# A change to a kernel

A Trainium2 kernel in raw Bass. Each change is traced through the code before it is run; then its result is given, and at the end why.

## The inputs

The reference program's inputs, by name, type and shape:

~~~text
x: float32 [50000, 96]
src: int32 [50000]
dst: int32 [50000]
edge_attr_32: float32 [50000, 32]
L0_gnn_W: float32 [96, 96]
L0_gnn_b: float32 [96]
L1_gnn_W1_msg: float32 [96, 96]
L1_gnn_W1_edge: float32 [32, 96]
L1_gnn_W1_root: float32 [96, 96]
L1_gnn_b1: float32 [96]
L1_gnn_W2_msg: float32 [96, 96]
L1_gnn_W2_edge: float32 [32, 96]
L1_gnn_W2_root: float32 [96, 96]
L1_gnn_b2: float32 [96]
L2_gnn_W: float32 [96, 96]
L2_gnn_b: float32 [96]
L3_gnn_W: float32 [96, 96]
L3_gnn_att_src: float32 [96]
L3_gnn_att_dst: float32 [96]
L3_gnn_bias: float32 [96]
~~~

## The kernel

This version passes the check below. Parts that the changes do not touch are left out, as marked.

~~~python
import numpy as np
import concourse.bass as bass
from concourse import mybir
from contextlib import ExitStack
F32 = mybir.dt.float32
I32 = mybir.dt.int32
F16 = mybir.dt.float16
ALU = mybir.AluOpType
ACT = mybir.ActivationFunctionType
D = 96
DE = 32
Q = 8
# ... lines 13 to 15 left out
LATE = 43
K = 391
KP = K + K % 2
NP = 128 * K
EP = NP
NCH = (K + Q - 1) // Q
FIX = K
TR = EP + 128
YW = D + 2
# ... lines 25 to 44 left out
def tiles(c):
    return min(Q, K - c * Q) if c < NCH else 1
def cols(c):
    first = c * Q if c < NCH else FIX
    return slice(first, first + tiles(c))
def rows(table, c):
    if c < NCH:
        return table[0:EP, :].rearrange("(p k) d -> p k d", p=128)[:, cols(c), :]
    return table[EP:TR, :].rearrange("(p k) d -> p k d", k=1)
STARTS = [b * Q for b in range(NCH - 1)] + [NCH * Q - 8, NCH * Q - 4, NCH * Q - 2, K, K + 1]
NL = len(STARTS) - 2
def width(c):
    return STARTS[c + 1] - STARTS[c]
def span(c):
    return slice(STARTS[c], STARTS[c + 1])
# ... lines 60 to 65 left out
def place(G, c):
    slot, first = STARTS[c] // Q % G.shape[1], STARTS[c] % Q
# ... lines 68 to 71 left out
    def __init__(self, k, name, slots, first=0):
        self.first = first
# ... lines 74 to 85 left out
def select_head(dve, k, F, tile, w):
    dve.tensor_scalar(F[:, 0, 0:w], F[:, 0, 0:w], k.head_early[:, 0:1], None, ALU.mult)
    dve.drain()
    for c in range(NCH - 1, NL):
        for q in range(width(c)):
            at = STARTS[c] + q
# ... lines 92 to 100 left out
    for first, last in zip(firsts, lasts):
# ... lines 102 to 133 left out
def segment_kernel(nc, x, src_k, dst_ext, dst_before, starts, edge_k, W0, b0, W1m, W1e, W1r, b1, W2m, W2e, W2r, b2,
                   Wg, bg, Wa, att, ba, out):
    ctx = ExitStack()
    with ctx:
        def sb(name, shape, dt=F32):
            return ctx.enter_context(nc.sbuf_tensor(name, shape, dt))
        def sem(name):
            return ctx.enter_context(nc.semaphore(name))
        dram = lambda name, shape: nc.dram_tensor(name, shape, F32).ap()
        xs = dram("xs", (NP, YW))
        t1, r1 = dram("t1", (TR, D)), dram("r1", (TR, D))
        t2, r2 = dram("t2", (TR, D)), dram("r2", (TR, D))
        t3 = dram("t3", (TR, 2 * D))
        t4 = dram("t4", (TR, D + 2))
        h0, h1, h2, h3 = (dram(f"h{i}", (128 * LATE_COL, w)) for i, w in enumerate((YW, D, 2 * D, YW)))
        h1b = dram("h1b", (128 * LATE_COL, D))
        xraw = dram("xraw", (128 * RAW * Q, D))
        k = Kept()
        k.sem = sem
        first, second, third, fourth, fifth = (ctx.enter_context(Stage(nc)) for _ in range(5))
        k.ident = sb("ident", [128, 128])
        k.before = sb("before", [128, 128])
        k.iota_lo = sb("iota_lo", [128, KP], F16)
        k.iota_hi = sb("iota_hi", [128, 128], F16)
        k.pid = sb("pid", [128, 1])
        k.pid_k = sb("pid_k", [128, 1])
        k.eps = sb("eps", [128, 1])
        k.msg_eps = sb("msg_eps", [128, 1])
        k.src = sb("src", [128, K], I32)
        k.nidx = sb("nidx", [128, K + 1], I32)
        k.dstf = sb("dstf", [128, K])
        k.next_same = sb("next_same", [128, K])
        k.dead = sb("dead", [128, K])
        k.lastok = sb("lastok", [128, K])
        k.cont = sb("cont", [128, K])
        k.restart = sb("restart", [128, K])
        k.carry_from = sb("carry_from", [128, 128])
        k.carry_into = sb("carry_into", [128, 128])
        k.through = sb("through", [D, 128])
        k.has_dead = sb("has_dead", [128, 1])
        k.no_carry = sb("no_carry", [128, 1])
        k.hrow = sb("hrow", [128, 1], I32)
        k.head_early = sb("head_early", [128, 1])
        k.raw_factor = sb("raw_factor", [128, RAW * Q])
        k.dst_in = sem("dst_in")
# ... lines 179 to 185 stand in the diff
        second.close()
        layer1(nc, k, fourth, third, "b", t2, r2, h1b, edge_k, W2e, (t3,), None)
        k.own = sb("own", [128, K + 1, 2])
        third.close()
        layer2(nc, k, fifth, fourth, t3, h2, t4, Wg, bg, Wa, att, ba)
        fourth.close()
        layer3(nc, k, fifth, t4, h3, out)
def numbering(nc, k, stage, src_k, dst_ext, x, xraw):
    EXACT = 3
    ctx = ExitStack()
    with ctx:
        def sb(name, shape, dt=F32):
            return ctx.enter_context(nc.sbuf_tensor("nu_" + name, shape, dt))
        def ps(name):
            return ctx.enter_context(nc.psum_tensor("nu_" + name, [128, 512], F32))
        def sem(name):
            return stage.sem("nu_" + name)
        dcur = sb("dcur", [128, K], I32)
        dnext = sb("dnext", [128, K], I32)
        last = sb("last", [128, K])
        lasti = sb("lasti", [128, K], I32)
        upto = sb("upto", [128, K])
        lasts = sb("lasts", [128, K])
        offs = sb("offs", [128, 1])
        g = sb("g", [128, K])
        hi = sb("hi", [128, K])
        lo = sb("lo", [128, K])
        t = sb("t", [128, K])
        ti = sb("ti", [128, K], I32)
        amount = sb("amount", [128, 2, K], I32)
        moving = sb("moving", [128, K], I32)
        moved = sb("moved", [128, BITS, K], I32)
        from_lo = sb("from_lo", [128, K])
        hot_lo = sb("hot_lo", [128, 2, Q, KP], F16)
        hot_hi = sb("hot_hi", [128, 2, Q, 128], F16)
        half_all = sb("half_all", [128, 1])
        nid = sb("nid", [128, K])
        summed = sb("summed", [128, K])
# ... lines 224 to 228 left out
        psC, psU, psO = ps("psC"), ps("psU"), ps("psO")
# ... lines 230 to 249 left out
        block = ctx.enter_context(nc.Block())
# ... lines 251 to 299 left out
        def _(dve):
# ... lines 301 to 345 left out
            for c in range(NCH):
# ... lines 347 to 351 left out
                n = tiles(c)
                dve.tensor_tensor(hot_hi[:, c % 2, 0:n, :], k.iota_hi[:, :].unsqueeze(1).to_broadcast([128, n, 128]),
                                  hi[:, cols(c)].unsqueeze(2).to_broadcast([128, n, 128]), ALU.is_equal)\
# ... lines 355 to 360 left out
            dve.tensor_tensor_scan(summed[:, :], psC[:, 0:K], g[:, :], 0.0, ALU.add, ALU.max)
# ... lines 362 to 367 left out
            dve.tensor_copy(fp[:, :], psO[:, 1:2])
            dve.drain()
            dve.scalar_tensor_tensor(zero_nodes[:, :], summed[:, :], fp[:, 0:1], nid[:, :],
                                     ALU.add, ALU.add).then_inc(listed, 1)
            dve.wait_ge(windows, 16)
            for b in reversed(range(BITS)):
                step = 1 << b
                dve.copy_predicated(E[:, step:K][:, ::-1], moved[:, b, step:K][:, ::-1], E[:, 0:K - step][:, ::-1])
                dve.drain()
            dve.copy_predicated(E[:, :], lasti[:, :], k.dstf[:, :])
            dve.drain()
            dve.tensor_copy(k.nidx[:, 0:K], E[:, :])
            dve.tensor_copy(k.nidx[:, FIX:FIX + 1], k.dstf[:, 0:1])
        @block.scalar
        def _(act):
            act.wait_ge(consts, 7)
            act.wait_ge(keyed, 1)
            for c in range(NCH):
                if c >= 2:
                    act.wait_ge(tallied, c - 1)
                for q in range(EXACT, tiles(c)):
                    made = act.activation(hot_lo[:, c % 2, q, :], k.iota_lo[:, :], ACT.Sign,
                                          bias=from_lo[:, c * Q + q:c * Q + q + 1])
                made.then_inc(upto_ready, 1)
        @block.tensor
        def _(pe):
            pe.wait_ge(consts, 7)
            pe.wait_ge(totals, 1)
            pe.matmul(psO[:, 0:1], k.before[:, :], upto[:, K - 1:K], start=True, stop=True).then_inc(offsets, 1)
            for c in range(NCH):
                pe.wait_ge(hot_ready, c + 1)
                for q in range(EXACT):
                    pe.matmul(psC[:, 0:KP], hot_hi[:, c % 2, q, :], hot_lo[:, c % 2, q, :],
                              start=c + q == 0, stop=c == NCH - 1 and q == EXACT - 1)
                pe.wait_ge(upto_ready, c + 1)
                for q in range(EXACT, tiles(c)):
                    done = pe.matmul(psU[:, 0:KP], hot_hi[:, c % 2, q, :], hot_lo[:, c % 2, q, :],
                                     start=c == 0 and q == EXACT, stop=c == NCH - 1 and q == tiles(c) - 1)
# ... lines 406 to 412 stand in the diff
    YRING = 4
    HELD_BACK = 36
    TILES = RAW * Q
    GROUPS = TILES // HOT
    LOOKS = 3
    ctx = ExitStack()
    with ctx:
        def sb(name, shape, dt=F32):
            return ctx.enter_context(nc.sbuf_tensor("en_" + name, shape, dt))
        def ps(name, banks=1):
            return ctx.enter_context(nc.psum_tensor("en_" + name, [128, banks * 512], F32))
        def sem(name):
            return stage.sem("en_" + name)
        dprev = sb("dprev", [128, 1], I32)
        ends = sb("ends", [128, 2, 128], I32)
        f = sb("f", [128, K + 1])
        s_hi = sb("s_hi", [128, K])
        s_from = sb("s_from", [128, K])
        hi = sb("hi", [128, K + 1])
        lo = sb("lo", [128, K + 1])
        t = sb("t", [128, K + 1])
        ti = sb("ti", [128, K + 1], I32)
        dcol = sb("dcol", [128, 1])
        late_dead = sb("late_dead", [128, 1])
        late_junk = sb("late_junk", [128, K - LATE_COL])
        pid_1 = sb("pid_1", [128, 1])
        after = sb("after", [128, 128])
# ... lines 440 to 446 stand in the diff
        picked = sb("picked", [128, LOOKS, KP], F16)
        table = sb("table", [128, 2, 2, KP], F16)
        low_bits = sb("low_bits", [128, K], I32)
        y = sb("y", [128, YRING, Q, YW])
        spare = k.O[:, HELD_BACK * Q:LATE * Q, :].rearrange("p a b -> p (a b)")
        turned_hi = k.O[:, LATE * Q:K, :].rearrange("p a b -> p (a b)")[:, 0:TILES * 64].bitcast(F16)
        halves = lambda at, n: spare[:, at // 2:(at + n) // 2].bitcast(F16)
        width = 2 * HOT * KP
        hots = lambda c: min(HOT, K - c * HOT) if c < NHOT else 1
        hot_at = lambda c: c * HOT if c < NHOT else FIX
        hot_s_lo = halves(0, width).rearrange("p (u q j) -> p u q j", u=2, q=HOT)
        hot_lo = halves(width, width).rearrange("p (u q j) -> p u q j", u=2, q=HOT)
        hot_s_hi, hot_hi, hot_hi_p = (
            halves(2 * width + i * 2 * HOT * 128, 2 * HOT * 128).rearrange("p (u q j) -> p u q j", u=2, q=HOT)
            for i in range(3))
# ... lines 462 to 468 stand in the diff
        s_signs = sem("s_signs")
        s_hot = sem("s_hot")
        s_tallied = sem("s_tallied")
        hot = sem("hot")
        weighted_p = sem("weighted_p")
        weighted_lo = sem("weighted_lo")
        tallied = sem("tallied")
        ident_ready = sem("ident_ready")
        src_turned = sem("src_turned")
        src_copied = sem("src_copied")
        tabled = sem("tabled")
        spread = sem("spread")
        looked = sem("looked")
        raw_rooted = sem("raw_rooted")
        floored = sem("floored")
        rooted = sem("rooted")
        placed_rows = sem("placed_rows")
        x_in = [sem(f"x_in{u}") for u in range(YRING)]
        scaled = sem("scaled")
# ... lines 488 to 500 stand in the diff
                    sp.wait_ge(x_out[u], 16 * (c // YRING))
                sp.dma_start(y[:, u, 0:tiles(c), 0:D], rows(x, c)).then_inc(x_in[u], 16)
            for c in range(YRING - 1):
                load(c)
            for c in range(NCH):
                sp.wait_ge(scaled, c + 1)
                sp.wait_ge(headed, c + 1)
                sp.dma_start(rows(xs, c), y[:, c % YRING, 0:tiles(c), :]).then_inc(x_out[c % YRING], 16)
                if c + YRING - 1 < NCH:
                    load(c + YRING - 1)
            for u in range(YRING):
                sp.wait_ge(x_out[u], 16 * rounds(NCH, u, YRING))
        @block.gpsimd
        def _(pool):
            pool.memset(after[:, :], 1.0).then_inc(consts, 1)
            pool.wait_ge(consts, 1)
            pool.affine_select(out=after[:, :], in_=after[:, :], compare_op=ALU.is_gt, fill=0.0,
                               base=0, pattern=[[-1, 128]], channel_multiplier=1).then_inc(consts, 1)
            for c in range(LATE):
                if c >= RING:
                    pool.wait_ge(placed[c % RING], 128 * (c // RING))
                if c == HELD_BACK:
                    pool.wait_ge(s_tallied, NHOT)
                    pool.wait_ge(tallied, NHOT + 1)
                for q in range(tiles(c)):
                    at = cols(c).start + q
                    pool.indirect_dma_start(k.O[:, at, :], None, x,
                                            bass.IndirectOffsetOnAxis(k.nidx[:, at:at + 1], 0))\
                        .then_inc(placed[c % RING], 16)
        @block.vector
        def _(dve):
            dve.tensor_copy(ident_16[:, :], k.ident[:, :]).then_inc(ident_ready, 1)
            dve.memset(table[:, :, :, :], 0.0)
            dve.tensor_copy(psI[:, 0:KP // 2], k.iota_lo[:, :].bitcast(F32))
            dve.tensor_copy(psI[:, KP // 2:KP // 2 + 64], k.iota_hi[:, :].bitcast(F32))
            dve.tensor_copy(f[:, 0:K], k.src[:, :])
            dve.drain()
            split(dve, f[:, 0:K], s_hi[:, :], lo[:, 0:K], t[:, 0:K], ti[:, 0:K])
# ... lines 539 to 545 stand in the diff
            dve.memset(k.cont[:, 0:1], 0.0)
            dve.drain()
            dve.tensor_copy(t[:, 1:K], k.cont[:, 1:K])
            dve.tensor_copy(t[:, 0:1], k.no_carry[:, :])
            dve.drain()
            dve.tensor_tensor_scan(f[:, 0:K], t[:, 0:K], t[:, 0:K], 1.0, ALU.mult, ALU.mult)
            dve.tensor_scalar(k.no_carry[:, :], k.no_carry[:, :], -1.0, BIG, ALU.add, ALU.mult)
            dve.drain()
            dve.tensor_scalar(t[:, 0:K], k.next_same[:, :], -1.0, 1.0, ALU.mult, ALU.add)
            dve.tensor_scalar(k.restart[:, :], k.cont[:, :], -1.0, BIG, ALU.add, ALU.mult)
            dve.drain()
            dve.tensor_tensor(k.dead[:, :], f[:, 0:K], t[:, 0:K], ALU.mult)
            dve.drain()
            dve.tensor_tensor(k.lastok[:, :], t[:, 0:K], k.dead[:, :], ALU.subtract)
            dve.scalar_tensor_tensor(hi[:, 0:K], k.dead[:, :], 1.0, k.iota_lo[:, 0:K], ALU.mult, ALU.mult,
                                     accum_out=dcol[:, :])
            dve.scalar_tensor_tensor(lo[:, 0:K], k.dead[:, :], 1.0, k.dead[:, :], ALU.mult, ALU.mult,
                                     accum_out=k.has_dead[:, :])
            dve.scalar_tensor_tensor(late_junk[:, :], k.dead[:, LATE_COL:K], 1.0, k.dead[:, LATE_COL:K],
                                     ALU.mult, ALU.mult, accum_out=late_dead[:, :])
            dve.tensor_scalar(row[:, :], k.dead[:, :], -1.0, 1.0, ALU.mult, ALU.add)
            dve.drain()
            dve.tensor_scalar(k.head_early[:, :], late_dead[:, :], -1.0, 1.0, ALU.mult, ALU.add)
            dve.drain()
            dve.tensor_tensor(dcol[:, :], dcol[:, :], k.head_early[:, :], ALU.mult)
            dve.tensor_scalar(pid_1[:, :], k.pid[:, :], 1.0, None, ALU.add)
            dve.tensor_copy(f[:, :], k.nidx[:, :])
            dve.drain()
            split(dve, f[:, :], hi[:, :], lo[:, :], t[:, :], ti[:, :])
            dve.drain()
            dve.scalar_tensor_tensor(hi[:, 0:K], hi[:, 0:K], 1.0, row[:, :], ALU.add, ALU.mult)
            dve.scalar_tensor_tensor(hi[:, FIX:FIX + 1], hi[:, FIX:FIX + 1], 1.0, k.has_dead[:, :],
                                     ALU.add, ALU.mult)
            dve.drain()
            dve.tensor_scalar(hi[:, :], hi[:, :], -1.0, None, ALU.add)
            dve.drain()
            for c in range(NHOT + 1):
                u, n = c % 2, hots(c)
                at = slice(hot_at(c), hot_at(c) + n)
                alike = lambda keys: (iota_hi.unsqueeze(1).to_broadcast([128, n, 128]),
                                      keys[:, at].unsqueeze(2).to_broadcast([128, n, 128]), ALU.is_equal)
# ... lines 587 to 594 left out
                    weight = float(c * HOT + q + 1) if c < NHOT else pid_1[:, 0:1]
                    made = dve.tensor_scalar(hot_lo[:, u, q, :], iota_lo, lo[:, at.start + q:at.start + q + 1],
                                             weight, ALU.is_equal, ALU.mult)
                made.then_inc(weighted_lo, 1)
            def write_table(i, values):
                dve.tensor_copy(ti[:, 0:K], values)
                dve.drain()
                dve.tensor_scalar(low_bits[:, :], ti[:, 0:K], 255, None, ALU.bitwise_and)
                dve.drain()
                dve.tensor_copy(table[:, i, 1, 0:K], low_bits[:, :])
                dve.tensor_tensor(table[:, i, 0, 0:K], values, low_bits[:, :], ALU.subtract).then_inc(tabled, 1)
            def look(n):
                i, tile = n // TILES, n % TILES
                dve.wait_ge(spread, n + 1)
                dve.scalar_tensor_tensor(picked[:, n % LOOKS, 0:K], k.iota_lo[:, 0:K], s_lo[:, tile:tile + 1], psL[n % 2][:, 0:K],
                                         ALU.is_equal, ALU.mult, accum_out=found[:, i, tile:tile + 1])\
                   .then_inc(looked, 1)
            dve.memset(y[:, :, :, COUNT:COUNT + 1], 1.0)
            dve.scalar_tensor_tensor(k.hrow[:, :], k.pid[:, :], float(LATE_COL), dcol[:, :], ALU.mult, ALU.add)
            dve.scalar_tensor_tensor(k.carry_from[:, :], ends[:, 0, :], k.dstf[:, K - 1:K], k.before[:, :],
                                     ALU.is_equal, ALU.mult)
            dve.scalar_tensor_tensor(k.carry_into[:, :], ends[:, 1, :], k.dstf[:, 0:1], after[:, :],
                                     ALU.is_equal, ALU.mult)
            dve.memset(shifted[:, 0:1], 0.0)
            dve.tensor_tensor(shifted[:, 1:128], ends[0:D, 1, 0:127], ends[0:D, 0, 1:128], ALU.is_equal)
            dve.tensor_tensor(k.through[:, :], ends[0:D, 0, :], ends[0:D, 1, :], ALU.is_equal)
            dve.drain()
            dve.tensor_tensor(k.through[:, :], k.through[:, :], shifted[:, :], ALU.mult)
            dve.drain()
            dve.tensor_scalar(k.through[:, :], k.through[:, :], -1.0, BIG, ALU.add, ALU.mult)
            dve.wait_ge(s_tallied, NHOT)
            dve.tensor_copy(t[:, 0:K], psS[:, 0:K])
            dve.drain()
            dve.tensor_tensor(inv_out[:, 1:K], t[:, 1:K], t[:, 0:K - 1], ALU.subtract)
            dve.tensor_tensor(inv_out[:, 0:1], t[:, 0:1], t[:, K - 1:K], ALU.add)
            dve.drain()
            dve.tensor_scalar(s_hi[:, :], inv_out[:, :], 0.5, 1.0, ALU.mult, ALU.max).then_inc(floored, 1)
            dve.drain()
# ... lines 633 to 639 stand in the diff
            dve.tensor_tensor(t[:, 0:K], t[:, 0:K], psA[:, 0:K], ALU.mult)
            dve.drain()
            dve.tensor_scalar(t[:, 0:K], t[:, 0:K], WHOLE, None, ALU.add)
            dve.drain()
            dve.tensor_scalar(t[:, 0:K], t[:, 0:K], -WHOLE, None, ALU.add)
            dve.drain()
            dve.tensor_scalar(t[:, 0:K], t[:, 0:K], float(K), -1.0, ALU.mult, ALU.add)
            dve.drain()
            dve.tensor_tensor(row[:, :], t[:, 0:K], psB[:, 0:K], ALU.add).then_inc(placed_rows, 1)
            dve.drain()
            write_table(1, row[:, :])
            for c in range(NCH):
                u, n = c % YRING, tiles(c)
                dve.wait_ge(x_in[u], 16 * (c // YRING + 1))
                dve.tensor_tensor(y[:, u, 0:n, 0:D], y[:, u, 0:n, 0:D],
                                  factor[:, cols(c)].unsqueeze(2).to_broadcast([128, n, D]),
                                  ALU.mult).then_inc(scaled, 1)
# ... lines 657 to 666 stand in the diff
        @block.scalar
        def _(act):
            act.wait_ge(keyed, 1)
            for c in range(NHOT + 1):
                u, n = c % 2, hots(c)
                if c < NHOT:
                    if c >= 2:
                        act.wait_ge(s_tallied, c - 1)
                    for q in range(n):
                        made = act.activation(hot_s_lo[:, u, q, :], k.iota_lo[:, :], ACT.Sign,
                                              bias=s_from[:, c * HOT + q:c * HOT + q + 1])
                    made.then_inc(s_signs, 1)
                act.wait_ge(hot, c + 1)
                act.activation(hot_hi_p[:, u, 0:n, :], hot_hi[:, u, 0:n, :], ACT.Copy,
                               scale=k.pid[:, :] if c < NHOT else 128.0).then_inc(weighted_p, 1)
                if c < GROUPS:
                    act.wait_ge(src_turned, c + 1)
                    act.activation(turned_hi[:, c * HOT * 128:(c + 1) * HOT * 128], psT[:, :], ACT.Copy)\
                       .then_inc(src_copied, 1)
            act.wait_ge(floored, 1)
            act.activation(inv_out[:, :], s_hi[:, :], ACT.Sqrt).then_inc(rooted, 1)
            act.wait_ge(placed_rows, 1)
            for c in range(NCH):
                u = c % YRING
                if c >= YRING:
                    act.wait_ge(x_out[u], 16 * (c // YRING))
                act.activation(y[:, u, 0:tiles(c), ROW], row[:, cols(c)], ACT.Copy).then_inc(headed, 1)
                if c == TILES // LOOKS + 4:
                    act.wait_ge(looked, TILES)
                    act.activation(found[:, 0, :], found[:, 0, :], ACT.Sqrt).then_inc(raw_rooted, 1)
        @block.tensor
        def _(pe):
            for c in range(NHOT + 1):
                u, n = c % 2, hots(c)
                first, final = c == 0, c == NHOT
                if c < NHOT:
                    pe.wait_ge(s_hot, c + 1)
                    if c < GROUPS:
# ... lines 705 to 724 left out
                done.then_inc(tallied, 1)
            pe.wait_ge(src_copied, GROUPS)
            for i in range(2 * TILES):
                if i % TILES == 0:
                    pe.wait_ge(tabled, i // TILES + 1)
                if i >= 2:
                    pe.wait_ge(looked, i - 1)
                tile = i % TILES
                for part in range(2):
                    done = pe.matmul(psL[i % 2][:, 0:KP], turned_hi[:, tile * 128:(tile + 1) * 128],
                                     table[:, i // TILES, part, :], start=part == 0, stop=part == 1)
                done.then_inc(spread, 1)
def layer0(nc, k, stage, old, x, xraw, xs, hist, t1, r1, W0, b0, Wm, Wr, b):
    SLOTS = 4
    HALF = Q // 2
    ctx = ExitStack()
    with ctx:
        def sb(name, shape, dt=F32):
            return ctx.enter_context(nc.sbuf_tensor("l0_" + name, shape, dt))
        def ps(name, banks):
            return ctx.enter_context(nc.psum_tensor("l0_" + name, [128, banks * 512], F32))
        def sem(name):
            return stage.sem("l0_" + name)
        w0 = sb("w0", [D, D])
        b0r = sb("b0r", [128, D])
        no_head = sb("no_head", [128, 1])
        w = sb("w", [D + 1, 2 * D])
        G = sb("G", [128, SLOTS, Q, YW])
        F = sb("F", [128, 1, YW])
        inv = sb("inv", [128, 4, Q])
        st = sb("st", [128, Q, 6])
        mv = sb("mv", [128, 2, Q, 2])
        rstd = sb("rstd", [128, 2, Q])
        shift = sb("shift", [128, 2, Q])
        sT = sb("sT", [D, 2, Q * 128])
        xT = sb("xT", [D + 1, 2, Q * 128])
        tr_out = sb("tr_out", [128, 2, Q, 2 * D])
        psS, psX, psN, psP = ps("psS", 1), ps("psX", 1), ps("psN", 2), ps("psP", 4)
# ... lines 763 to 768 stand in the diff
        placed = [k.sem(f"l0_placed{c}") for c in range(LATE, NCH + 1)]
        kept = [sem(f"kept{s}") for s in range(SLOTS)]
        headed = k.sem("l0_headed")
        ready = sem("ready")
        chained = sem("chained")
        carried = sem("carried")
        counted = sem("counted")
        turned_s = sem("turned_s")
        copied_s = sem("copied_s")
        mixed = sem("mixed")
        joined = sem("joined")
        measured = sem("measured")
        rooted = sem("rooted")
        factored = sem("factored")
        normed = sem("normed")
        turned_x = sem("turned_x")
        copied_x = sem("copied_x")
        multiplied = sem("multiplied")
        taken = sem("taken")
        stored = [sem(f"stored{u}") for u in range(2)]
        tile = lambda c: place(G, c) if c < NL else F[:, :, :]
        parts = lambda c: [range(a, min(a + HALF, width(c))) for a in range(0, width(c), HALF)]
        LAST = NL + 2
        block = ctx.enter_context(nc.Block())
        @block.sync
        def _(sp):
            clear(sp, old.sems)
            sp.dma_start(w0[:, :], W0).then_inc(weights, 16)
            sp.dma_start(w[0:D, 0:D], Wm).then_inc(weights, 16)
            sp.dma_start(w[0:D, D:2 * D], Wr).then_inc(weights, 16)
            sp.dma_start(w[D:D + 1, D:2 * D], b).then_inc(weights, 16)
            sp.dma_start(b0r[:, :], b0.to_broadcast([128, D])).then_inc(weights, 16)
            raw_rows = xraw.rearrange("(p c q) d -> p c q d", p=128, q=Q)
            def load_raw(c):
                s = c % SLOTS
                if c >= SLOTS:
                    sp.wait_ge(turned_s, fours(c - SLOTS + 1))
# ... lines 806 to 813 left out
                    load_raw(t + 2)
                if t < NCH - 1:
                    sp.wait_ge(chained, t + 1)
                    sp.dma_start(sums_of(hist, t), tile(t)).then_inc(kept[t % SLOTS], 16)
                c = t - 2
                if c >= 0:
                    u, n = c % 2, width(c)
                    sp.wait_ge(taken, c + 1)
                    sp.dma_start(part_of(t1, c), tr_out[:, u, 0:n, 0:D]).then_inc(stored[u], 16)
                    sp.dma_start(part_of(r1, c), tr_out[:, u, 0:n, D:2 * D]).then_inc(stored[u], 16)
            for u in range(2):
                sp.wait_ge(stored[u], 32 * rounds(NL + 1, u, 2))
        @block.gpsimd
        def _(pool):
            for c in range(LATE, NCH + 1):
                for q in range(tiles(c)):
                    at = cols(c).start + q
                    pool.indirect_dma_start(k.O[:, at, :], None, x,
                                            bass.IndirectOffsetOnAxis(k.nidx[:, at:at + 1], 0))\
                        .then_inc(placed[c - LATE], 16)
            for c in range(RAW, NL):
                s = c % SLOTS
                if SLOTS <= c < NCH:
                    pool.wait_ge(turned_s, fours(c - SLOTS + 1))
                    pool.wait_ge(counted, c - SLOTS + 1)
                    pool.wait_ge(chained, c - SLOTS + 2)
                    pool.wait_ge(kept[s], 16 * (c // SLOTS))
                for q in range(width(c)):
                    at = STARTS[c] + q
                    pool.indirect_dma_start(tile(c)[:, q, :], None, xs,
                                            bass.IndirectOffsetOnAxis(k.src[:, at:at + 1], 0))\
                        .then_inc(gathered.of(c), 16)
            for s in range(SLOTS):
                pool.wait_ge(kept[s], 16 * kept_before(s, SLOTS))
            pool.indirect_dma_start(F[:, 0, :], None, hist, bass.IndirectOffsetOnAxis(k.hrow[:, 0:1], 0))\
                .then_inc(headed, 16)
        @block.vector
        def _(dve):
# ... lines 852 to 857 stand in the diff
                    dve.wait_ge(raw_in[c % SLOTS], 16 * (c // SLOTS + 1))
                    dve.memset(S[:, :, COUNT:YW], 1.0)
                    dve.tensor_tensor(S[:, :, 0:D], S[:, :, 0:D],
                                      k.raw_factor[:, span(c)].unsqueeze(2).to_broadcast([128, Q, D]), ALU.mult)
                else:
                    dve.wait_ge(gathered.of(c), gathered.by(c))
                    dve.tensor_copy(k.src[:, span(c)], S[:, :, ROW])
                dve.drain()
                for q in range(width(c)):
                    at = STARTS[c] + q
                    if at:
                        before = S[:, q - 1, 0:ROW] if q else tile(c - 1)[:, width(c - 1) - 1, 0:ROW]
                        done = dve.scalar_tensor_tensor(S[:, q, 0:ROW], before, k.cont[:, at:at + 1],
                                                        S[:, q, 0:ROW], ALU.mult, ALU.add)
                        if q < width(c) - 1:
                            dve.drain()
                done.then_inc(chained, 1)
            def close():
                dve.wait_ge(headed, 16)
                select_head(dve, k, F, tile, ROW)
                dve.wait_ge(carried, 1)
                dve.tensor_tensor(F[:, 0, 0:ROW], F[:, 0, 0:ROW], sums, ALU.add).then_inc(chained, 1)
# ... lines 880 to 889 stand in the diff
                if c < NL:
                    dve.tensor_tensor(v, v, k.lastok[:, span(c)], ALU.mult)
                    dve.drain()
                dve.wait_ge(mixed, c + 1)
                for q in range(n):
                    at = STARTS[c] + q
                    last = dve.scalar_tensor_tensor(k.O[:, at, :], N[:, q, 0:D], inv[:, c % 4, q:q + 1],
                                                    k.O[:, at, :], ALU.mult, ALU.add)
                last.then_inc(joined, 1)
                dve.drain()
                norm_stats(dve, lambda q: k.O[:, STARTS[c] + q, :], n, st, mv, u, measured)
            def factors(c):
                u, n = c % 2, width(c)
                dve.wait_ge(rooted, c + 1)
                dve.reciprocal(rstd[:, u, 0:n], rstd[:, u, 0:n])
                dve.drain()
                norm_shift(dve, mv, rstd, shift, u, n, factored)
            for t in range(LAST + 1):
                if t < NCH:
                    chain(t)
                if 1 <= t < NL + 2:
                    join(t - 1)
                    factors(t - 1)
                if t == NCH - 1:
                    for c in range(NCH, NL):
                        chain(c)
                if t == NCH:
                    close()
            dve.tensor_scalar(no_head[:, :], k.has_dead[:, :], -float(FAR), float(FAR), ALU.mult, ALU.add)
            dve.scalar_tensor_tensor(k.nidx[:, 0:K], k.dead[:, :], float(FAR), k.nidx[:, 0:K], ALU.mult, ALU.add)
            dve.drain()
            dve.tensor_tensor(k.nidx[:, FIX:FIX + 1], no_head[:, :], k.nidx[:, FIX:FIX + 1], ALU.add)
        @block.scalar
        def _(act):
            def count(c):
                act.wait_ge(chained, c + 1)
                if c >= 4:
                    act.wait_ge(joined, c - 3)
# ... lines 928 to 932 left out
            def apply(c):
                act.wait_ge(factored, c + 1)
                own = lambda q: k.O[:, STARTS[c] + q, :]
# ... lines 936 to 971 left out
        def _(pe):
# ... lines 973 to 982 left out
            def turn_x(c, i):
                pe.wait_ge(normed, c + 1)
                turn_half(c, i, psX, lambda q: k.O[:, STARTS[c] + q, :], copied_x, turned_x)
# ... lines 986 to 1014 left out
def layer1(nc, k, stage, old, name, table, root_rows, hist, edge_k, We, to, node):
    first = name == "a"
# ... lines 1017 to 1019 left out
    with ctx:
        def sb(tag, shape, dt=F32):
            return ctx.enter_context(nc.sbuf_tensor(f"l1{name}_{tag}", shape, dt))
        def ps(tag, banks):
            return ctx.enter_context(nc.psum_tensor(f"l1{name}_{tag}", [128, banks * 512], F32))
        def sem(tag):
            return stage.sem(f"l1{name}_{tag}")
# ... lines 1027 to 1033 left out
        if first:
# ... lines 1035 to 1038 left out
            psT, psP = ps("psT", 2), ps("psP", 4)
            P = psP[:, :].rearrange("p (q d) -> p q d", q=Q)
# ... lines 1041 to 1074 left out
        V = lambda c: E[STARTS[c] // Q % WAYS][:, STARTS[c] % Q:STARTS[c] % Q + width(c), 0:D]
        LAST = NL + 1
        block = ctx.enter_context(nc.Block())
        @block.sync
        def _(sp):
# ... lines 1080 to 1104 left out
            def keep(h):
                sp.wait_ge(chained, h + 1)
                sp.dma_start(sums_of(hist, h), tile(h)).then_inc(kept[STARTS[h] // Q % SLOTS], 16)
# ... lines 1108 to 1122 left out
        def _(pool):
            for c in range(NL):
# ... lines 1125 to 1129 left out
                for q in range(width(c)):
                    at = STARTS[c] + q
# ... lines 1132 to 1139 left out
        def _(dve):
# ... lines 1141 to 1144 left out
            def chain(c):
# ... lines 1146 to 1157 left out
                for q in range(width(c)):
                    at = STARTS[c] + q
# ... lines 1160 to 1178 left out
            def join(c):
# ... lines 1180 to 1183 left out
                if c < NL:
                    for q in range(n):
                        at = STARTS[c] + q
# ... lines 1187 to 1195 left out
                else:
                    dve.scalar_tensor_tensor(leaked[:, 0:n, :], r, LEAK, r, ALU.mult, ALU.max).then_inc(joined, 1)
                    dve.drain()
                    dve.tensor_tensor(k.O[:, span(c), :], k.O[:, span(c), :], leaked[:, 0:n, :], ALU.add)
                    dve.drain()
                    norm_stats(dve, lambda q: k.O[:, STARTS[c] + q, :], n, st, mv, c % 2, measured)
# ... lines 1202 to 1229 left out
        def _(act):
# ... lines 1231 to 1251 left out
            def apply(c):
                u, n = c % 2, width(c)
                act.wait_ge(factored, c + 1)
                own = lambda q: k.O[:, STARTS[c] + q, :]
# ... lines 1256 to 1259 left out
                act.activation(m[:, 0:n, :], k.O[:, span(c), :], ACT.Relu).then_inc(relued, 1)
# ... lines 1261 to 1274 left out
        def _(pe):
            pe.wait_ge(weights, 64 if first else 16)
            pe.wait_ge(ready, 1)
            def edges(c):
# ... lines 1279 to 1285 left out
                for a in range(0, width(c), 4):
                    n, at = min(4, width(c) - a), STARTS[c] % Q + a
# ... lines 1288 to 1290 left out
                    pe.wait_ge(edge_in[at // 4], 16 * (STARTS[c] // Q + 1))
# ... lines 1292 to 1323 left out
def layer2(nc, k, stage, old, table, hist, t4, Wg, bg, Wa, att, ba):
# ... lines 1325 to 1327 left out
    with ctx:
        def sb(name, shape, dt=F32):
            return ctx.enter_context(nc.sbuf_tensor("l2_" + name, shape, dt))
        def ps(name, banks):
            return ctx.enter_context(nc.psum_tensor("l2_" + name, [128, banks * 512], F32))
        def sem(name):
            return stage.sem("l2_" + name)
# ... lines 1335 to 1350 left out
        psT, psX, psN, psP = ps("psT", 2), ps("psX", 2), ps("psN", 2), ps("psP", 2)
# ... lines 1352 to 1354 left out
        P0 = psP[:, 0:PACK * W4].rearrange("p (q d) -> p q d", q=PACK)
        P1 = psP[:, 512:512 + (Q - PACK) * W4].rearrange("p (q d) -> p q d", q=Q - PACK)
# ... lines 1357 to 1386 left out
        LATE = 0
        LAST = NL + LATE + 6
        block = ctx.enter_context(nc.Block())
        @block.sync
        def _(sp):
# ... lines 1392 to 1398 left out
            for t in range(LAST + 1):
# ... lines 1400 to 1402 left out
                for c in due(t - 6, LATE):
# ... lines 1404 to 1409 left out
        def _(pool):
            for c in range(NL):
# ... lines 1412 to 1415 left out
                for q in range(width(c)):
                    at = STARTS[c] + q
# ... lines 1418 to 1425 left out
        def _(dve):
# ... lines 1427 to 1433 left out
            def chain(c):
# ... lines 1435 to 1437 left out
                for q in range(width(c)):
                    at = STARTS[c] + q
# ... lines 1440 to 1452 left out
            def join(c):
# ... lines 1454 to 1458 left out
                if c < NL:
                    for q in range(n):
                        at = STARTS[c] + q
                        last = dve.scalar_tensor_tensor(inv[:, u, q, :], inv[:, u, q, :], k.lastok[:, at:at + 1],
                                                        k.O[:, at, :], ALU.mult, ALU.add)
                else:
                    last = dve.tensor_tensor(v, v, k.O[:, span(c), :], ALU.add)
                last.then_inc(joined, 1)
            def measure(c):
                u, n = c % 2, width(c)
                dve.wait_ge(mixed, c + 1)
                dve.tensor_tensor(k.O[:, span(c), :], k.O[:, span(c), :], N[:, 0:n, 0:D], ALU.add).then_inc(added, 1)
                dve.drain()
                norm_stats(dve, lambda q: k.O[:, STARTS[c] + q, :], n, st, mv, u, measured)
# ... lines 1473 to 1478 left out
            for t in range(LAST + 1):
                for c in due(t - 4, LATE):
                    factors(c)
                for c in due(t - 3, LATE):
# ... lines 1483 to 1485 left out
                for c in due(t - 1, LATE):
# ... lines 1487 to 1489 left out
                for c in due(t - 6, LATE):
                    take_own(c)
        @block.scalar
        def _(act):
# ... lines 1494 to 1513 left out
            def apply(c):
                act.wait_ge(factored, c + 1)
                own = lambda q: k.O[:, STARTS[c] + q, :]
# ... lines 1517 to 1533 left out
            for t in range(LAST + 1):
                for c in due(t - 2, LATE):
                    copy_v(c)
                for c in due(t - 6, LATE):
                    take(c)
                for c in due(t - 5, LATE):
                    copy_x(c)
                for c in due(t - 4, LATE):
                    apply(c)
                for c in due(t - 3, LATE):
                    root(c)
                for c in due(t, LATE):
                    invert(c)
        @block.tensor
        def _(pe):
# ... lines 1549 to 1566 left out
            def turn_x(c):
# ... lines 1568 to 1570 left out
                turn(pe, psX, lambda q: k.O[:, STARTS[c] + q, :], width(c), k.ident).then_inc(turned_x, 1)
# ... lines 1572 to 1580 left out
            for t in range(LAST + 1):
                for c in due(t - 2, LATE):
                    mix(c)
                for c in due(t - 5, LATE):
                    multiply(c)
                for c in due(t - 4, LATE):
                    turn_x(c)
                for c in due(t - 1, LATE):
# ... lines 1589 to 1593 left out
def layer3(nc, k, stage, t4, hist, out):
# ... lines 1595 to 1598 left out
    with ctx:
        def sb(name, shape, dt=F32):
            return ctx.enter_context(nc.sbuf_tensor("l3_" + name, shape, dt))
        def ps(name):
            return ctx.enter_context(nc.psum_tensor("l3_" + name, [128, 512], F32))
        def sem(name):
            return stage.sem("l3_" + name)
# ... lines 1606 to 1663 left out
        block = ctx.enter_context(nc.Block())
        @block.sync
        def _(sp):
            for t in range(NL + 2):
# ... lines 1668 to 1672 left out
                if 0 <= c < NCH - 1:
                    sp.wait_ge(chained, c + 1)
                    sp.dma_start(sums_of(hist, c), tile(c)).then_inc(kept[STARTS[c] // Q % SLOTS], 16)
        @block.gpsimd
        def _(pool):
            def gather(c):
# ... lines 1679 to 1683 left out
                for q in range(width(c)):
                    at = STARTS[c] + q
# ... lines 1686 to 1693 left out
            def scatter(c):
                u = c % 2
                pool.wait_ge(normed, c + 1)
                for q in range(width(c)):
                    at = STARTS[c] + q
                    pool.indirect_dma_start(out, bass.IndirectOffsetOnAxis(k.nidx[:, at:at + 1], 0),
                                            k.O[:, at, :], None, bounds_check=NP - 1,
# ... lines 1701 to 1711 left out
        def _(dve):
# ... lines 1713 to 1728 left out
            def score(c):
                u, at, n = c % 2, STARTS[c], width(c)
# ... lines 1731 to 1792 left out
            def weigh(c):
# ... lines 1794 to 1801 left out
                dve.tensor_tensor(share[:, u, :, 0:n], ex[:, u, 2:4, 0:n],
                                  total[:, 0:n].unsqueeze(1).to_broadcast([128, 2, n]), ALU.mult)\
# ... lines 1804 to 1811 left out
            def measure(c):
                u, n = c % 2, width(c)
                dve.wait_ge(tanhed, c + 1)
                dve.tensor_tensor(e_out[:, c % 3, 0:n, :], tanhs[:, 0:n, :], k.O[:, span(c), :], ALU.add)\
# ... lines 1816 to 1839 left out
        def _(act):
# ... lines 1841 to 1878 left out
            def apply(c):
                u, n = c % 2, width(c)
                act.wait_ge(factored, c + 1)
                norm_apply(act, lambda q: e_out[:, c % 3, q, :], lambda q: k.O[:, STARTS[c] + q, :], rstd, shift, u, n)\
# ... lines 1883 to 1906 left out
def kernel(**inputs):
# ... lines 1908 to 1930 left out
    args = [put("x_pad", x), put("src_k", src.reshape(128, K)), put("dst_ext", dst_ext),
            put("dst_before", dst_ext[0:EP:K].reshape(128, 1)), put("starts", starts), put("edge_k", by_tile(attr))]
# ... lines 1933 to 1938 left out
~~~

## The check

Each version is built for the chip and then run in the instruction-level simulator with its race detector on. The run must end, and the outputs must be finite and agree with the reference within bounds. A version can fail by a data race, a semaphore race, a deadlock, NaN or inf, wrong values, a read of memory that it has not written, or a refusal by the build. The simulator fills memory that was never written with NaN and refuses most reads of bytes that still belong to an earlier tile.

## Change 1, to the kernel above

~~~diff
--- before.py
+++ after.py
@@ -179,7 +179,7 @@
         k.src_in = sem("src_in")
         numbering(nc, k, first, src_k, dst_ext, x, xraw)
         k.O = sb("O", [128, K + 1, D])
-        entry(nc, k, first, x, dst_before, starts, xs, b0)
+        entry(nc, k, first, x, dst_before, starts, xs)
         layer0(nc, k, second, first, x, xraw, xs, h0, t1, r1, W0, b0, W1m, W1r, b1)
         first.close()
         layer1(nc, k, third, second, "a", t1, r1, h1, edge_k, W1e, (t2, r2), (W2m, W2r, b2))
@@ -406,7 +406,7 @@
                 done.then_inc(tallied, 1)
             pe.wait_ge(row_sums, 1)
             pe.matmul(psO[:, 1:2], k.before[:, :], summed[:, K - 1:K], start=True, stop=True).then_inc(row_offs, 1)
-def entry(nc, k, stage, x, dst_before, starts, xs, b0):
+def entry(nc, k, stage, x, dst_before, starts, xs):
     RING = 8
     HOT = 4
     NHOT = (K + HOT - 1) // HOT
@@ -440,7 +440,6 @@
         shifted = sb("shifted", [D, 128])
         row = sb("row", [128, K])
         inv_out = sb("inv_out", [128, K])
-        b0r = sb("b0r", [128, D])
         ident_16 = sb("ident_16", [128, 128], F16)
         s_lo = sb("s_lo", [128, TILES])
         found = sb("found", [128, 2, TILES])
@@ -462,7 +461,7 @@
         psS, psA, psB, psI, psC, psT = ps("psS"), ps("psA"), ps("psB"), ps("psI"), ps("psC"), ps("psT")
         psL = [ps("psL0"), ps("psL1")]
         iota_lo, iota_hi = psI[:, 0:KP // 2].bitcast(F16), psI[:, KP // 2:KP // 2 + 64].bitcast(F16)
-        factor, b0p = psC[:, 0:K], psC[:, K:K + D]
+        factor = psC[:, 0:K]
         loaded = sem("loaded")
         consts = sem("consts")
         keyed = sem("keyed")
@@ -488,13 +487,13 @@
         headed = sem("headed")
         x_out = [sem(f"x_out{u}") for u in range(YRING)]
         placed = [k.sem(f"en_placed{s}") for s in range(RING)]
+        k.early_placed = placed
         block = ctx.enter_context(nc.Block())
         @block.sync
         def _(sp):
             sp.dma_start(dprev[:, :], dst_before).then_inc(loaded, 16)
             sp.dma_start(ends[:, 0, :], starts[0:1, :].to_broadcast([128, 128])).then_inc(loaded, 16)
             sp.dma_start(ends[:, 1, :], starts[1:2, :].to_broadcast([128, 128])).then_inc(loaded, 16)
-            sp.dma_start(b0r[:, :], b0.to_broadcast([128, D])).then_inc(loaded, 16)
             def load(c):
                 u = c % YRING
                 if c >= YRING:
@@ -539,7 +538,7 @@
             dve.drain()
             dve.tensor_scalar(s_from[:, :], lo[:, 0:K], -1.0, 0.5, ALU.mult, ALU.add).then_inc(keyed, 1)
             dve.tensor_copy(s_lo[:, :], lo[:, 0:TILES])
-            dve.wait_ge(loaded, 64)
+            dve.wait_ge(loaded, 48)
             dve.wait_ge(consts, 2)
             dve.tensor_tensor(k.no_carry[:, :], k.dstf[:, 0:1], dprev[:, :], ALU.is_equal)
             dve.tensor_tensor(k.cont[:, 1:K], k.dstf[:, 1:K], k.dstf[:, 0:K - 1], ALU.is_equal)
@@ -633,7 +632,6 @@
             write_table(0, s_hi[:, :])
             dve.wait_ge(rooted, 1)
             dve.reciprocal(factor, inv_out[:, :])
-            dve.tensor_copy(b0p, b0r[:, :])
             dve.wait_ge(tallied, NHOT + 1)
             dve.reciprocal(t[:, 0:K], psB[:, 0:K])
             dve.drain()
@@ -657,10 +655,6 @@
                 dve.drain()
                 for i in range(c * LOOKS, min((c + 1) * LOOKS, 2 * TILES)):
                     look(i)
-                if c < LATE:
-                    dve.wait_ge(placed[c % RING], 128 * (c // RING) + 16 * tiles(c))
-                    dve.tensor_tensor(k.O[:, cols(c), :], k.O[:, cols(c), :],
-                                      b0p.unsqueeze(1).to_broadcast([128, tiles(c), D]), ALU.add)
             dve.wait_ge(raw_rooted, 1)
             dve.reciprocal(k.raw_factor[:, :], found[:, 0, :])
             dve.tensor_copy(k.src[:, 0:TILES], found[:, 1, :])
@@ -763,6 +757,7 @@
         N = psN[:, :].rearrange("p (q d) -> p q d", q=Q)
         P = psP[:, :].rearrange("p (b d) -> p b d", b=4)
         sums = psN[:, 512:512 + ROW]
+        b0p = psP[:, 4 * D:5 * D]
         weights = sem("weights")
         gathered = Landed(k, "l0", SLOTS, RAW)
         raw_in = [sem(f"raw_in{s}") for s in range(SLOTS)]
@@ -852,6 +847,7 @@
             dve.memset(w[D:D + 1, 0:D], 0.0)
             dve.memset(xT[D:D + 1, :, :], 1.0).then_inc(ready, 1)
             dve.wait_ge(weights, 80)
+            dve.tensor_copy(b0p, b0r[:, :])
             def chain(c):
                 S = tile(c)
                 if c < RAW:
@@ -880,10 +876,14 @@
             def join(c):
                 u, n, v = c % 2, width(c), inv[:, c % 4, 0:width(c)]
                 block = STARTS[c] // Q if c < NL else NCH
-                if block >= LATE and (c == NL or STARTS[c] % Q == 0):
-                    dve.wait_ge(placed[block - LATE], 16 * tiles(block))
+                if c == NL or STARTS[c] % Q == 0:
+                    if block < LATE:
+                        early = k.early_placed
+                        dve.wait_ge(early[block % len(early)], 128 * (block // len(early)) + 16 * tiles(block))
+                    else:
+                        dve.wait_ge(placed[block - LATE], 16 * tiles(block))
                     dve.tensor_tensor(k.O[:, cols(block), :], k.O[:, cols(block), :],
-                                      b0r[:, :].unsqueeze(1).to_broadcast([128, tiles(block), D]), ALU.add)
+                                      b0p.unsqueeze(1).to_broadcast([128, tiles(block), D]), ALU.add)
                 dve.wait_ge(counted, c + 1)
                 dve.reciprocal(v, v)
                 dve.drain()
~~~

### Trace

1. The diff, in order.
 - `segment_kernel`/`entry` signature: `b0` is no longer passed to `entry`.
 - `entry` buffers: SBUF `b0r` goes, and PSUM `b0p` in `psC[:, K:K + D]` goes.
 - `entry`: `k.early_placed = placed` keeps eight semaphores for later use.
 - `entry` sync and vector: the fourth `loaded` DMA goes, the wait becomes 48, and the `b0p` copy goes.
 - `entry` vector loop: the wait on `placed` and the add into `k.O` for c < 43 go.
 - `layer0`: `b0p = psP[:, 4 * D:5 * D]`, filled once by VectorE from `b0r`.
 - `layer0` `join`: adds the bias for every block, waiting on `early` or `placed`, and reads `b0p`.

2. Does 48 match `loaded`? The remaining DMAs are `dprev`, `ends[:, 0]` and `ends[:, 1]`, each adding 16. The total is 48, so the wait still needs every one of them.

3. Are the kept semaphores alive and unreset in `layer0`? They come from `k.sem(f"en_placed{s}")`, and `k.sem = sem` is the outer function's helper on the outer context. `clear(sp, old.sems)` names the stage's semaphores, while `entry`'s others come from `stage.sem`. The printed code therefore leaves these eight out of the clear.

4. Do the counts fit? Pool issues blocks 0 to 42, eight gathers each, 128 per block, into slot c % 8.
 - Block 0 waits for 128 on slot 0.
 - Block 20 waits for 128*2 + 128 = 384 on slot 4, met by blocks 4, 12 and 20.
 - Block 42 waits for 128*5 + 128 = 768 on slot 2, met by blocks 2, 10, 18, 26, 34 and 42.
 
 Could block 8's increments meet block 0's wait? Pool runs `pool.wait_ge(placed[c % RING], 128 * (c // RING))` before issuing block 8, so its increments start only at 128. One block per slot is in flight, and the full count means landed. No semaphore race is found here.

5. Does removing the wait in `entry` expose the gathers? They read `k.nidx` and write rows below 344. `layer0`'s Pool writes `k.O` only from block 43 up. Its printed rewrite of `k.nidx` follows the VectorE loop, whose joins wait for every block. The overlay in `k.O` from block 36 is protected by `pool.wait_ge(s_tallied, NHOT)` and `pool.wait_ge(tallied, NHOT + 1)` at c == 36, both unchanged.

6. Is the bias added exactly once per row? K = 391 gives NCH = 49. STARTS ends 384, 388, 390, 391, 392, so NL = 51. The condition holds for c = 0 to 48 and for c = 51. Blocks 0 to 47 have eight tiles, block 48 has seven at c = 48, and c = 51 takes block 49, column 391. Blocks 43 to 49 index `placed[0]` to `placed[6]`, the seven created. At c = 48 the add covers columns 384 to 390, before c = 49 and 50 use their parts. Each row is covered once.

7. Is `b0p` written before it is read, with legal operands? `dve.wait_ge(weights, 80)` covers the five DMAs, `b0r` included, and the copy follows. `chain(0)` has drains before the first `join`. The add takes one PSUM input and one SBUF input with fp32 output to SBUF. The Trainium skill's PSUM page allows at most one PSUM tensor input to VectorE, so the operand is legal.

8. Which bank holds `b0p`? Columns 384 to 479 of `psP` lie in the first of its four 512-column banks. The four tensors take 1 + 1 + 2 + 4 = 8 banks, so no bank is left for it alone. `P` views all four banks of `psP`. The weights `w` are 192 columns wide, and two such results fill 0 to 383 of a bank, so the bytes may well be disjoint. Would a matmul's start flag destroy the bias? The PSUM page says it clears bits across the bank and leaves the data. Value loss is not shown.

9. Is sharing the bank harmless, then? The same page says TensorE writing a bank and quadrant while VectorE reads it is an error even at disjoint columns, and that ScalarE reading it beside VectorE is one too. All 128 partitions are involved. The product in `psP` must therefore be ordered against each `b0p` read.

10. Run a middle trip. At t = 21 VectorE runs `chain(21)`, `join(20)`, `factors(20)`. The product for c = 19 needs `normed` for 19, which needs `factored`, signalled by `factors(19)` at t = 20. After that signal VectorE goes through `chain(21)`, which waits on `gathered`, and reaches the add in `join(20)`. Its only wait there is `early[20 % 8]`, a gather finished long before. The waits `counted, c + 1` and `mixed, c + 1` come after the add. No printed VectorE wait names `multiplied`, `taken` or `copied_x`.

11. Could the gathers or ScalarE order it indirectly? For block 21, Pool waits for `turned_s`, `counted`, `chained` and `kept` of older tiles, none of them a product of 19. `rooted` in `factors(19)` precedes normalising 19 and so cannot follow its product. The product of 19 is thus not ordered before the add in `join(20)`.

12. Could TensorE be held until after that add? It would need a signal that VectorE raises after it, such as `joined` or `measured` of 20. The PE body and the rest of ScalarE (lines 936 to 1014) are left out, so an order placing each product behind the next tile's transpose cannot be excluded outright. Even then, that product and its evacuation would have to end before the add in `join(21)`. The printed store schedule, `c = t - 2` waiting on `taken`, puts the evacuation of 19 in the round of `join(20)`. That round matches plain overlap.

13. Does the older layout carry the same sharing? The old `b0p` sat in `psC`, whose printed accesses are all VectorE, and the late blocks read `b0r` from SBUF. `sums` lies in the second bank of `psN`, where late joins of width at most four use only the first. The new line is the one that puts a long-lived VectorE constant in a bank TensorE writes every round.

14. Ranking. Counts, lifetimes, coverage and operands hold up. The one fault is the unordered use of `psP`'s first bank: `join` reads `b0p` while TensorE writes products there and they are copied out. It recurs from the earliest joins on. The unseen PE order is the reservation. The forecast is a PSUM bank conflict reported as a data race.

Verdict before the run: it fails with a data race (chance of passing: 24 in 100).

### Result

The version failed with a data race.

~~~text
PsumBankConflict: PSUM bank conflict (core 0): PE WRITE(l0_psP) and the earlier DVE READ(l0_psP) both use PSUM bank 4, partitions 0-31, and nothing orders them: the earlier instruction is DVE instruction #1173 and engine PE is only synchronized with DVE instructions through #1172.
Prior Instruction I-8661 : DVE TensorTensor wait:S[en_placed1]>=128 out=[dt.float32@O_set+768:[[37632, 128], [1, 768]]] in=[dt.float32@O_set+768:[[37632, 128], [1, 768]], dt.float32@l0_psP_set+384:[[2048, 128], [0, 8], [1, 96]]] op=AluOpType.add 
Current Instruction I-12945 :  PE Matmult wait:S[l0_copied_x]>=2 out=[dt.float32@l0_psP_set:[[2048, 128], [1, 192]]] in=[dt.float32@l0_w_set:[[192, 97], [1, 192]], dt.float32@l0_xT_set:[[2048, 97], [1, 128]]] start_tensor_calc=True stop_tensor_calc=True tile_size=(128, 128) tile_position=(0, 0) 
~~~

## Trying a fix

Steps 9 and 10 found it: DVE #1173, the `b0p` read waiting on `en_placed1`, is `join(1)`'s add; the PE write at `l0_psP` column 0 is likely tile 0's product, ordered only through #1172. With all eight banks in use, the bias must stay in SBUF `b0r`.

~~~diff
--- before.py
+++ after.py
@@ -758,5 +758,4 @@
         P = psP[:, :].rearrange("p (b d) -> p b d", b=4)
         sums = psN[:, 512:512 + ROW]
-        b0p = psP[:, 4 * D:5 * D]
         weights = sem("weights")
         gathered = Landed(k, "l0", SLOTS, RAW)
@@ -848,5 +847,4 @@
             dve.memset(xT[D:D + 1, :, :], 1.0).then_inc(ready, 1)
             dve.wait_ge(weights, 80)
-            dve.tensor_copy(b0p, b0r[:, :])
             def chain(c):
                 S = tile(c)
@@ -884,5 +882,5 @@
                         dve.wait_ge(placed[block - LATE], 16 * tiles(block))
                     dve.tensor_tensor(k.O[:, cols(block), :], k.O[:, cols(block), :],
-                                      b0p.unsqueeze(1).to_broadcast([128, tiles(block), D]), ALU.add)
+                                      b0r[:, :].unsqueeze(1).to_broadcast([128, tiles(block), D]), ALU.add)
                 dve.wait_ge(counted, c + 1)
                 dve.reciprocal(v, v)
~~~

The bias add no longer touches PSUM, and `b0r` has landed by `weights` 80. The late blocks already used this operand before the change. Both inputs start at partition 0, and no buffer or semaphore is added. The move of the early adds into `join` stays. The remaining risk is a hidden fault in the early gathers, but their counts of 128 per block and their separate semaphores hold on recount. Chance of passing: 90 in 100.

The patched version passed the check.

The pass confirms that the bias read from SBUF removes the bank conflict, and that the kept counts hold in this check; the patched version was not run on a chip. The patch cures the fault, adds no wait and gives up only the PSUM copy. "must stay in SBUF" is too strong: waits around each product could also order a shared bank. Naming tile 0's product guessed at left-out lines.

## Why change 1 failed

The deciding rule is in the Trainium skill's PSUM page: accesses by two engines to one bank and quadrant must be ordered, whatever columns they use. Before the change the early bias sat in `psC`, whose printed accesses are all VectorE's, and the late blocks read `b0r`. If the two overlap on a chip, that page gives `PSUM_COLLISION` and mostly wrong read data; how often they would overlap was not measured.

The trace in hindsight. The forecast was right, and by the real cause. Steps 8 to 10 decided it: shared bank, disjoint columns no defence, and the product of one tile unordered with the add in the next tile's `join`. The message shows that pattern, likely at tiles 0 and 1 where step 10 used 19 and 20.

The bank sum, NL = 51, the seven late semaphores and the counts 128, 384 and 768 recount correctly.

Step 12 rested on the left-out PE body; the message settles its doubt, since PE is ordered only through the instruction before the add. Step 10's "a gather finished long before" was not needed, but the code bears it out: in `entry`, Pool waits for 384 on slot 4 before it issues block 28, and only later issues the gather that `chain(21)` awaits. The patched version keeps the early semaphores and their counts, which supports steps 3 to 6.

To carry over. When a long-lived constant moves into unused columns of a PSUM bank, list every other engine that touches that bank in the same 32-partition quadrants and check that each of its accesses is ordered against the write and each read of the constant; disjoint columns do not help.
